# First version of a hand-synchronised gated cross-attention (top-32) and FFN block in raw Bass, software-pipelined over eight 512-token groups

A Trainium2 kernel in raw Bass, reviewed for correctness before it was run.

## The reference

~~~python
import numpy as np
import jax
import jax.numpy as jnp
def _softmax(x, axis=-1):
    return jax.nn.softmax(x, axis=axis)
def _gelu(x):
    return jax.nn.gelu(x, approximate=True)
def _silu(x):
    return jax.nn.silu(x)
def _sigmoid(x):
    return jax.nn.sigmoid(x)
def _layernorm(x, axis=-1, eps=1e-05):
    m = jnp.mean(x, axis=axis, keepdims=True)
    v = jnp.var(x, axis=axis, keepdims=True)
    return (x - m) / jnp.sqrt(v + eps)
def _scatter_add(tgt, idx, src, axis=0):
    return tgt.at[idx].add(src)
def _segment_sum(src, seg, n):
    return jax.ops.segment_sum(src, seg, n)
kernel_name = 'mk_flamingo_gated_d1_seqx_r4_81bc9b'
def setup_inputs(seed: int=0):
    np.random.seed(seed)
    _w = jnp.asarray
    def _rec_inputs():
        import jax
        import jax.numpy as jnp
        _rk = jax.random.key(seed)
        x = 7.22e-05 + 1 * jax.random.normal(jax.random.fold_in(_rk, 1), (4, 1024, 256), jnp.float32)
        _lenS = 1024 - jax.random.randint(jax.random.fold_in(_rk, 7), (4,), 0, max(1, 1024 // 4) + 1, jnp.int32)
        _lenS2 = 154 - jax.random.randint(jax.random.fold_in(_rk, 8), (4,), 0, max(1, 154 // 4) + 1, jnp.int32)
        _ctx_1024P = jax.random.normal(jax.random.fold_in(_rk, 11), (4, 16, 256), jnp.float32)
        _ctx_1024c = jax.random.dirichlet(jax.random.fold_in(_rk, 511), 0.3 * jnp.ones((16,), jnp.float32), (4, 154))
        _ctx_1024t = jnp.einsum('bsk,bkd->bsd', _ctx_1024c, _ctx_1024P)
        _ctx_1024t = _ctx_1024t * jax.lax.rsqrt(jnp.mean(jnp.square(_ctx_1024t)) + 1e-12) * 0.953939
        ctx_1024 = 2.81802e-05 + 1.00001 * (_ctx_1024t + 0.3 * jax.random.normal(jax.random.fold_in(_rk, 611), (4, 154, 256), jnp.float32))
        _g = jax.random.normal(jax.random.fold_in(_rk, 9001), (2, 1), jnp.float32)
        _g = jnp.sign(_g) * jnp.maximum(jnp.abs(_g), 1.0) + (_g == 0) * 1.0
        g_xattn = _g[0]
        g_ffn = _g[1]
        return (x, ctx_1024, g_xattn, g_ffn)
    x, ctx_1024, g_xattn, g_ffn = _rec_inputs()
    def _L0_xattn_setup():
        import jax, jax.numpy as jnp
        import numpy as np
        B, T, S, D = (4, 512, 1024, 256)
        TOP_K = 32
        def _read(query, mem_state, top_k, Wq, bq, Wk, bk, Wv, bv, Wo, bo):
            b, t, d = query.shape
            s = mem_state.shape[1]
            scale = 1.0 / np.sqrt(d)
            q = query @ Wq.T + bq
            k = mem_state @ Wk.T + bk
            v = mem_state @ Wv.T + bv
            scores = jnp.einsum('btd,bsd->bts', q, k) * scale
            if top_k < s:
                vals, idx = jax.lax.top_k(scores, top_k)
                b_ix = jnp.arange(b)[:, None, None]
                t_ix = jnp.arange(t)[None, :, None]
                masked = jnp.full_like(scores, -jnp.inf)
                scores = masked.at[b_ix, t_ix, idx].set(vals)
            attn = jax.nn.softmax(scores, axis=-1)
            ctx = jnp.einsum('bts,bsd->btd', attn, v)
            return ctx @ Wo.T + bo
        key = jax.random.key(seed)
        ks = jax.random.split(key, 12)
        std = 0.02
        inp = {'query': jax.random.normal(ks[0], (B, T, D), dtype=jnp.float32), 'mem_state': jax.random.normal(ks[1], (B, S, D), dtype=jnp.float32), 'top_k': TOP_K, 'Wq': jax.random.normal(ks[2], (D, D), dtype=jnp.float32) * std, 'bq': jnp.zeros((D,), dtype=jnp.float32), 'Wk': jax.random.normal(ks[3], (D, D), dtype=jnp.float32) * std, 'bk': jnp.zeros((D,), dtype=jnp.float32), 'Wv': jax.random.normal(ks[4], (D, D), dtype=jnp.float32) * std, 'bv': jnp.zeros((D,), dtype=jnp.float32), 'Wo': jax.random.normal(ks[5], (D, D), dtype=jnp.float32) * std, 'bo': jnp.zeros((D,), dtype=jnp.float32)}
        return inp
    _L0_xattn_all = _L0_xattn_setup()
    _L0_xattn_in = {k: v for k, v in _L0_xattn_all.items() if k in ('Wq', 'bq', 'Wk', 'bk', 'Wv', 'bv', 'Wo', 'bo')}
    del _L0_xattn_all
    def _L0_ffn_setup():
        import jax, jax.numpy as jnp
        import numpy as np
        HIDDEN = 256
        INTER = 1024
        key = jax.random.key(seed)
        k1, k2, k3, k4, k5 = jax.random.split(key, 5)
        hidden_states = jax.random.normal(k1, (4, 512, HIDDEN), dtype=jnp.float32)
        W1 = jax.random.normal(k2, (HIDDEN, INTER), dtype=jnp.float32) * (1.0 / np.sqrt(HIDDEN))
        b1 = jax.random.normal(k3, (INTER,), dtype=jnp.float32) * 0.02
        W2 = jax.random.normal(k4, (INTER, HIDDEN), dtype=jnp.float32) * (1.0 / np.sqrt(INTER))
        b2 = jax.random.normal(k5, (HIDDEN,), dtype=jnp.float32) * 0.02
        return {'hidden_states': hidden_states, 'W1': W1, 'b1': b1, 'W2': W2, 'b2': b2}
    _L0_ffn_all = _L0_ffn_setup()
    _L0_ffn_in = {k: v for k, v in _L0_ffn_all.items() if k in ('W1', 'b1', 'W2', 'b2')}
    del _L0_ffn_all
    return {'x': x, 'ctx_1024': ctx_1024, 'g_xattn': g_xattn, 'g_ffn': g_ffn, 'L0_xattn_Wq': _L0_xattn_in['Wq'], 'L0_xattn_bq': _L0_xattn_in['bq'], 'L0_xattn_Wk': _L0_xattn_in['Wk'], 'L0_xattn_bk': _L0_xattn_in['bk'], 'L0_xattn_Wv': _L0_xattn_in['Wv'], 'L0_xattn_bv': _L0_xattn_in['bv'], 'L0_xattn_Wo': _L0_xattn_in['Wo'], 'L0_xattn_bo': _L0_xattn_in['bo'], 'L0_ffn_W1': _L0_ffn_in['W1'], 'L0_ffn_b1': _L0_ffn_in['b1'], 'L0_ffn_W2': _L0_ffn_in['W2'], 'L0_ffn_b2': _L0_ffn_in['b2']}
def reference(x, ctx_1024, g_xattn, g_ffn, L0_xattn_Wq, L0_xattn_bq, L0_xattn_Wk, L0_xattn_bk, L0_xattn_Wv, L0_xattn_bv, L0_xattn_Wo, L0_xattn_bo, L0_ffn_W1, L0_ffn_b1, L0_ffn_W2, L0_ffn_b2):
    import jax
    import jax.numpy as jnp
    def _L0_xattn_ref(query, mem_state, top_k, Wq, bq, Wk, bk, Wv, bv, Wo, bo):
        import jax, jax.numpy as jnp
        import numpy as np
        B, T, S, D = (4, 512, 1024, 256)
        TOP_K = 32
        def _read(query, mem_state, top_k, Wq, bq, Wk, bk, Wv, bv, Wo, bo):
            b, t, d = query.shape
            s = mem_state.shape[1]
            scale = 1.0 / np.sqrt(d)
            q = query @ Wq.T + bq
            k = mem_state @ Wk.T + bk
            v = mem_state @ Wv.T + bv
            scores = jnp.einsum('btd,bsd->bts', q, k) * scale
            if top_k < s:
                vals, idx = jax.lax.top_k(scores, top_k)
                b_ix = jnp.arange(b)[:, None, None]
                t_ix = jnp.arange(t)[None, :, None]
                masked = jnp.full_like(scores, -jnp.inf)
                scores = masked.at[b_ix, t_ix, idx].set(vals)
            attn = jax.nn.softmax(scores, axis=-1)
            ctx = jnp.einsum('bts,bsd->btd', attn, v)
            return ctx @ Wo.T + bo
        return _read(query, mem_state, top_k, Wq, bq, Wk, bk, Wv, bv, Wo, bo)
    def _L0_ffn_ref(hidden_states, W1, b1, W2, b2):
        import jax, jax.numpy as jnp
        import numpy as np
        HIDDEN = 256
        INTER = 1024
        h = jax.nn.relu(jnp.einsum('bsh,hi->bsi', hidden_states, W1) + b1)
        return jnp.einsum('bsi,ih->bsh', h, W2) + b2
    x = x + jnp.tanh(g_xattn[0]) * _L0_xattn_ref(_layernorm(x, axis=-1), ctx_1024, 32, L0_xattn_Wq, L0_xattn_bq, L0_xattn_Wk, L0_xattn_bk, L0_xattn_Wv, L0_xattn_bv, L0_xattn_Wo, L0_xattn_bo)
    x = x + jnp.tanh(g_ffn[0]) * _L0_ffn_ref(_layernorm(x, axis=-1), L0_ffn_W1, L0_ffn_b1, L0_ffn_W2, L0_ffn_b2)
    return x
_drawn_inputs = setup_inputs
def setup_inputs(seed=0):
    import zlib
    import numpy as np
    out = dict(_drawn_inputs(seed))
    spreads = {'L0_xattn_bq': (0.0, 0.727),
     'L0_xattn_bk': (0.0, 0.8),
     'L0_xattn_bv': (0.0, 0.306),
     'L0_xattn_bo': (0.0, 0.1)}
    factors = {'L0_ffn_b1': 5.14, 'L0_ffn_b2': 3.7}
    for name, (base, spread) in spreads.items():
        noise = np.random.default_rng([zlib.crc32(name.encode()), seed]).standard_normal(out[name].shape)
        drawn = base * np.exp(spread * noise) if base else spread * noise
        out[name] = jnp.asarray(drawn.astype(out[name].dtype))
    for name, factor in factors.items():
        out[name] = (out[name] * factor).astype(out[name].dtype)
    return out
~~~

## The kernel

A first version; none has passed the check yet.

The kernel folds Wq/Wk into one key projection and Wv/Wo/tanh into one value projection. It then runs LayerNorm, top-32 attention and a ReLU FFN over eight groups of 512 tokens, with the FFN of one group overlapping the attention of the next. Float32 accuracy is kept by splitting operands into float32r high and low parts and summing three products. Every cross-engine dependency is ordered by a named counting semaphore. The prologue's weight buffers share SBUF with the FFN's later work buffers.

~~~python
import concourse.bass as bass
from concourse import mybir
from contextlib import ExitStack
B, T, S, D, F = 4, 1024, 154, 256, 1024
P = 128
TILES = 4
GROUP = TILES * P
GROUPS = B * T // GROUP
PER_BATCH = T // GROUP
KD = D // P
KF = F // P
SR = S - P
TOPK = 32
ROUNDS = TOPK // 8
STEPS = 4 * ROUNDS + 1
SCALE = float(D) ** -0.5
EPS = 1e-5
TAKEN = -3.4e38
HALF = B * S // 2
def gated_block(nc, x, w_qk, ctx_t, w_vo, small, w1, w2, out):
    f32, f32r = mybir.dt.float32, mybir.dt.float32r
    ALU, ACT = mybir.AluOpType, mybir.ActivationFunctionType
    stack = ExitStack()
    with stack:
        def sb(name, shape, dt=f32):
            return stack.enter_context(nc.sbuf_tensor(name, shape, dt))
        def bank(name):
            return stack.enter_context(nc.psum_tensor(name, [P, 512], f32))
        def sem(name):
            return stack.enter_context(nc.semaphore(name))
        with ExitStack() as early:
            def sb_early(name, shape, dt=f32):
                return early.enter_context(nc.sbuf_tensor(name, shape, dt))
            wqk_in = sb_early("wqk_in", [P, KD, 2 * D + 2])
            ctx_in = sb_early("ctx_in", [P, KD, B * S])
            wvo_in = sb_early("wvo_in", [P, KD, 2 * D + 1])
            bq_wide = sb_early("bq_wide", [P, KD, P])
            bv_wide = sb_early("bv_wide", [P, KD, P])
            wkq = sb_early("wkq", [P, KD, D + 1])
            kbq_wide = sb_early("kbq_wide", [P, KD, P])
            ctx_rest = sb_early("ctx_rest", [P, KD, B, P])
            w1_in = sb_early("w1_in", [P, KD, F])
            w2_in = sb_early("w2_in", [P, KF, D])
        x2b = sb("x2b", [P, TILES, D])
        hid = sb("hid", [P, 2, GROUP])
        hid_hi = sb("hid_hi", [P, KF, GROUP], f32r)
        hid_lo = sb("hid_lo", [P, KF, GROUP], f32r)
        x_all = sb("x_all", [P, GROUPS, TILES * D])
        small_in = sb("small_in", [P, 2 + KF + 2 * D])
        wk, wq = wqk_in[:, :, 0:D], wqk_in[:, :, D:2 * D]
        bq, bk = wqk_in[:, :, 2 * D:2 * D + 1], wqk_in[:, :, 2 * D + 1:2 * D + 2]
        wv, wo_t, bv = wvo_in[:, :, 0:D], wvo_in[:, :, D:2 * D], wvo_in[:, :, 2 * D:2 * D + 1]
        b1 = small_in[:, 2:2 + KF]
        bo = small_in[:, 2 + KF:2 + KF + D]
        b2 = small_in[:, 2 + KF + D:2 + KF + 2 * D]
        ident = sb("ident", [P, P])
        ones = sb("ones", [P, P])
        ones_r = sb("ones_r", [P, P], f32r)
        row0 = sb("row0", [P, P])
        neg_half = sb("neg_half", [P, TILES])
        tanh_g = sb("tanh_g", [P, 2])
        key_bias = sb("key_bias", [P, KD + 1])
        keys_hi = sb("keys_hi", [P, KD, B * S], f32r)
        keys_lo = sb("keys_lo", [P, KD, B * S], f32r)
        sbias_hi = sb("sbias_hi", [P, B * S], f32r)
        sbias = sb("sbias", [P, B * S], f32r)
        wvo = sb("wvo", [P, KD, D])
        vo_bias = sb("vo_bias", [P, D])
        values = sb("values", [P, 2, 2, D])
        vals_hi = sb("vals_hi", [P, B, D], f32r)
        vals_lo = sb("vals_lo", [P, B, D], f32r)
        vals_rest = sb("vals_rest", [P, B, D], f32r)
        w1_hi = sb("w1_hi", [P, KD, F], f32r)
        w1_lo = sb("w1_lo", [P, KD, F], f32r)
        w2_hi = sb("w2_hi", [P, KF, D], f32r)
        w2_lo = sb("w2_lo", [P, KF, D], f32r)
        b2_pair = sb("b2_pair", [P, 2, D])
        stats1 = sb("stats1", [P, TILES, 6])
        mv1 = sb("mv1", [P, TILES, 2])
        norm1 = sb("norm1", [P, 4, TILES])
        xn = sb("xn", [P, TILES, D])
        xnt_hi = sb("xnt_hi", [P, KD, GROUP], f32r)
        xnt_lo = sb("xnt_lo", [P, KD, GROUP], f32r)
        top = sb("top", [P, TILES, TOPK])
        neg_max = sb("neg_max", [P, TILES])
        left = sb("left", [P, TILES, S])
        probs = sb("probs", [P, TILES, S])
        picked = sb("picked", [P, TILES, 2 * P])
        denom = sb("denom", [P, TILES])
        inv_denom = sb("inv_denom", [P, TILES])
        pt_hi = sb("pt_hi", [P, 2, 2 * P], f32r)
        pt_lo = sb("pt_lo", [P, 2 * P], f32r)
        x2 = sb("x2", [P, TILES, D])
        stats2 = sb("stats2", [P, TILES, 6])
        mv2 = sb("mv2", [P, TILES, 2])
        norm2 = sb("norm2", [P, 3, TILES])
        x2n = sb("x2n", [P, TILES, D])
        x2nt_hi = sb("x2nt_hi", [P, KD, GROUP], f32r)
        x2nt_lo = sb("x2nt_lo", [P, KD, GROUP], f32r)
        y = sb("y", [P, TILES, D])
        z_ps = [bank("z_ps0"), bank("z_ps1")]
        tr_ps = [bank("tr_ps0"), bank("tr_ps1")]
        sc_ps = [bank("sc_ps0"), bank("sc_ps1")]
        y_ps = [bank("y_ps0"), bank("y_ps1")]
        qk_loaded, ctx_loaded, vo_loaded, small_loaded = sem("qk_loaded"), sem("ctx_loaded"), sem("vo_loaded"), sem("small_loaded")
        w1_loaded, w2_loaded, x_loaded = sem("w1_loaded"), sem("w2_loaded"), sem("x_loaded")
        zeroed = sem("zeroed")
        consts_made = sem("consts_made")
        tanh_made = sem("tanh_made")
        wide_made = sem("wide_made")
        wkq_ps_made, wkq_made, kbq_made = sem("wkq_ps_made"), sem("wkq_made"), sem("kbq_made")
        bias_ps_made, bias_made = sem("bias_ps_made"), sem("bias_made")
        keys_ps_made, keys_hi_made, keys_lo_made = sem("keys_ps_made"), sem("keys_hi_made"), sem("keys_lo_made")
        sbias_ps_made, sbias_hi_made, sbias_made = sem("sbias_ps_made"), sem("sbias_hi_made"), sem("sbias_made")
        rest_made = sem("rest_made")
        wvo_ps_made, wvo_made = sem("wvo_ps_made"), sem("wvo_made")
        vals_ps_made, vals_read, vals_lo_made = sem("vals_ps_made"), sem("vals_read"), sem("vals_lo_made")
        w1_hi_made, w2_hi_made, ffn_lo_made, b2_made = sem("w1_hi_made"), sem("w2_hi_made"), sem("ffn_lo_made"), sem("b2_made")
        stats1_step, norm1_step, xn_made = sem("stats1_step"), sem("norm1_step"), sem("xn_made")
        xnt_ps_made, xnt_hi_made, xnt_lo_made = sem("xnt_ps_made"), sem("xnt_hi_made"), sem("xnt_lo_made")
        scores_made, topk_step, probs_made = sem("scores_made"), sem("topk_step"), sem("probs_made")
        picked_made, rest_copied, inv_made = sem("picked_made"), sem("rest_copied"), sem("inv_made")
        pt_ps_made, pt_hi_made, pt_lo_made, att_made = sem("pt_ps_made"), sem("pt_hi_made"), sem("pt_lo_made"), sem("att_made")
        x2_made, stats2_step, norm2_step, x2n_made = sem("x2_made"), sem("stats2_step"), sem("norm2_step"), sem("x2n_made")
        x2nt_ps_made, x2nt_hi_made, x2nt_lo_made = sem("x2nt_ps_made"), sem("x2nt_hi_made"), sem("x2nt_lo_made")
        z_made, hid_made, hid_hi_made, hid_lo_made = sem("z_made"), sem("hid_made"), sem("hid_hi_made"), sem("hid_lo_made")
        x2b_made, ffn_made, y_made, y_stored = sem("x2b_made"), sem("ffn_made"), sem("y_made"), sem("y_stored")
        vector_waited, scalar_waited, pool_waited = sem("vector_waited"), sem("scalar_waited"), sem("pool_waited")
        def wait(eng, s, count):
            if not isinstance(count, int) or count > 0:
                eng.wait_ge(s, count)
        def apart(eng, waited, index):
            if not isinstance(index, int):
                eng.sem_inc(waited, 1)
        def sweep(eng, turn):
            turn(None, None, 0)
            turn(0, None, 1)
            with eng.Fori(1, GROUPS - 1) as i:
                turn(i, i - 1, i + 1)
            turn(GROUPS - 1, GROUPS - 2, None)
            turn(None, GROUPS - 1, None)
        block = stack.enter_context(nc.Block())
        @block.sync
        def _(sp):
            sp.dma_start(wqk_in[:], w_qk).then_inc(qk_loaded, 16)
            sp.dma_start(x_all[:, 0, :], x[0]).then_inc(x_loaded, 16)
            sp.dma_start(wvo_in[:], w_vo).then_inc(vo_loaded, 16)
            sp.wait_ge(x_loaded, 16)
            sp.dma_start(x_all[:, 1, :], x[1]).then_inc(x_loaded, 16)
            sp.dma_start(w1_in[:], w1).then_inc(w1_loaded, 16)
            sp.dma_start(w2_in[:], w2).then_inc(w2_loaded, 16)
            with sp.Fori(2, GROUPS) as i:
                sp.wait_ge(x_loaded, 16 * i)
                sp.dma_start(x_all[:, bass.ds(i, 1), :], x[bass.ds(i, 1)].rearrange("a p n -> p a n")).then_inc(x_loaded, 16)
            with sp.Fori(0, GROUPS) as i:
                sp.wait_ge(y_made, 2 * i + 2)
                sp.dma_start(out[bass.ds(i, 1)].rearrange("a p n -> p a n"),
                             y[:].rearrange("p j d -> p (j d)").unsqueeze(1)).then_inc(y_stored, 16)
            sp.wait_ge(y_stored, 16 * GROUPS)
        @block.tensor
        def _(pe):
            mm = pe.matmul
            def fold_keys():
                wait(pe, qk_loaded, 16)
                for m in range(KD):
                    for k in range(KD):
                        last = mm(z_ps[m][:, 0:D + 1], wk[:, k, m * P:(m + 1) * P], wqk_in[:, k, D:2 * D + 1],
                                  start=k == 0, stop=k == KD - 1)
                    last.then_inc(wkq_ps_made, 1)
                for m in range(KD):
                    for k in range(KD):
                        mm(y_ps[0][:, m:m + 1], wq[:, k, m * P:(m + 1) * P], bk[:, k, :], start=k == 0, stop=k == KD - 1)
                wait(pe, wide_made, 1)
                for k in range(KD):
                    last = mm(y_ps[0][:, KD:KD + 1], bq_wide[:, k, :], bk[:, k, :], start=k == 0, stop=k == KD - 1)
                last.then_inc(bias_ps_made, 1)
                wait(pe, ctx_loaded, 16)
                for m in range(KD):
                    for h in range(2):
                        dst = (sc_ps, tr_ps)[h][m]
                        for k in range(KD):
                            wait(pe, wkq_made, k + 1)
                            last = mm(dst[:, 0:HALF], wkq[:, k, m * P:(m + 1) * P], ctx_in[:, k, h * HALF:(h + 1) * HALF],
                                      start=k == 0, stop=k == KD - 1)
                        last.then_inc(keys_ps_made, 1)
                wait(pe, kbq_made, 2)
                for h in range(2):
                    for k in range(KD):
                        last = mm(z_ps[h][:, 0:HALF], kbq_wide[:, k, :], ctx_in[:, k, h * HALF:(h + 1) * HALF],
                                  start=k == 0, stop=k == KD - 1)
                    last.then_inc(sbias_ps_made, 1)
            def fold_values():
                wait(pe, vo_loaded, 16)
                wait(pe, sbias_made, 4)
                for m in range(KD):
                    for k in range(KD):
                        last = mm(z_ps[m][:, 0:D], wv[:, k, m * P:(m + 1) * P], wo_t[:, k, :], start=k == 0, stop=k == KD - 1)
                    last.then_inc(wvo_ps_made, 1)
                wait(pe, wide_made, 2)
                wait(pe, small_loaded, 16)
                wait(pe, bias_made, 1)
                for k in range(KD):
                    mm(y_ps[0][:, 0:D], bv_wide[:, k, :], wo_t[:, k, :], start=k == 0, stop=False)
                mm(y_ps[0][:, 0:D], row0[:], bo, start=False, stop=True).then_inc(wvo_ps_made, 1)
                wait(pe, rest_made, 3)
                wait(pe, wvo_made, 3)
                for n in range(2 * B):
                    b = n // 2
                    wait(pe, vals_read, 2 * (n - 1))
                    dst = z_ps[n % 2][:, 0:D]
                    for k in range(KD):
                        rows = ctx_rest[:, k, b, :] if n % 2 else ctx_in[:, k, b * S:b * S + P]
                        mm(dst, rows, wvo[:, k, :], start=k == 0, stop=False)
                    mm(dst, row0[:], vo_bias[:], start=False, stop=True).then_inc(vals_ps_made, 1)
            def transpose_xn(a, p):
                wait(pe, xn_made, TILES * a + 2 * p + 2)
                wait(pe, x2nt_lo_made, 2 * (a - 1) + p + 1)
                for k in range(KD):
                    for t in range(2):
                        last = pe.transpose(tr_ps[p][:, (2 * k + t) * P:(2 * k + t + 1) * P],
                                            xn[:, 2 * p + t, k * P:(k + 1) * P], ident[:])
                last.then_inc(xnt_ps_made, 1)
            def scores(a, j):
                wait(pe, xnt_lo_made, 2 * a + j // 2 + 1)
                wait(pe, probs_made, TILES * a + j - 1)
                at = (a // PER_BATCH) * S
                rows = slice(j * P, (j + 1) * P)
                dst = sc_ps[j % 2][:, 0:S]
                mm(dst, ones_r[:], sbias[:, bass.ds(at, S)], start=True, stop=False)
                for k in range(KD):
                    mm(dst, xnt_hi[:, k, rows], keys_hi[:, k, bass.ds(at, S)], start=False, stop=False)
                    mm(dst, xnt_hi[:, k, rows], keys_lo[:, k, bass.ds(at, S)], start=False, stop=False)
                    last = mm(dst, xnt_lo[:, k, rows], keys_hi[:, k, bass.ds(at, S)], start=False, stop=k == KD - 1)
                last.then_inc(scores_made, 1)
            def transpose_picked(a, p):
                wait(pe, rest_copied, 2 * a + p + 1)
                wait(pe, xnt_lo_made, 2 * a + p + 1)
                for c in range(2):
                    for t in range(2):
                        last = pe.transpose(tr_ps[p][:, (2 * c + t) * P:(2 * c + t + 1) * P],
                                            picked[:, 2 * p + t, c * P:(c + 1) * P], ident[:])
                last.then_inc(pt_ps_made, 1)
            def attend(a, p):
                wait(pe, pt_lo_made, 4 * a + 2 * p + 2)
                if p == 0:
                    wait(pe, y_made, 2 * (a - 1))
                else:
                    wait(pe, x2_made, TILES * a + 2)
                b = a // PER_BATCH
                for t in range(2):
                    dst = y_ps[0][:, t * D:(t + 1) * D]
                    rows = slice(t * P, (t + 1) * P)
                    hi, lo, rest = (v[:, bass.ds(b, 1), :].rearrange("p o d -> p (o d)") for v in (vals_hi, vals_lo, vals_rest))
                    mm(dst, pt_hi[:, 0, rows], hi, start=True, stop=False)
                    mm(dst, pt_hi[:, 0, rows], lo, start=False, stop=False)
                    mm(dst, pt_lo[:, rows], hi, start=False, stop=False)
                    last = mm(dst, pt_hi[:, 1, rows], rest, start=False, stop=True)
                last.then_inc(att_made, 1)
            def transpose_x2n(a, p):
                wait(pe, x2n_made, TILES * a + 2 * p + 2)
                wait(pe, pt_lo_made, 4 * a + 2 * p + 2)
                for k in range(KD):
                    for t in range(2):
                        last = pe.transpose(tr_ps[p][:, (2 * k + t) * P:(2 * k + t + 1) * P],
                                            x2n[:, 2 * p + t, k * P:(k + 1) * P], ident[:])
                last.then_inc(x2nt_ps_made, 1)
            def ffn_in(g, c):
                if c == 0:
                    wait(pe, x2nt_lo_made, 2 * g + 2)
                wait(pe, hid_hi_made, KF * g + c - 1)
                dst = z_ps[c % 2]
                cols = slice(c * P, (c + 1) * P)
                for k in range(KD):
                    mm(dst[:], w1_hi[:, k, cols], x2nt_hi[:, k, :], start=k == 0, stop=False)
                    mm(dst[:], w1_hi[:, k, cols], x2nt_lo[:, k, :], start=False, stop=False)
                    last = mm(dst[:], w1_lo[:, k, cols], x2nt_hi[:, k, :], start=False, stop=k == KD - 1)
                last.then_inc(z_made, 1)
            def ffn_out(a, g, j):
                dst = y_ps[1 - j // 2][:, (j % 2) * D:(j % 2 + 1) * D]
                rows = slice(j * P, (j + 1) * P)
                if j == 0:
                    wait(pe, y_made, 2 * g - 1)
                    wait(pe, hid_hi_made, KF * (g + 1))
                if j == 2:
                    wait(pe, x2_made, TILES * (g + 1 if a is None else a + 1))
                    wait(pe, y_made, 2 * g)
                for c in range(KF):
                    mm(dst, hid_hi[:, c, rows], w2_hi[:, c, :], start=c == 0, stop=False)
                    mm(dst, hid_hi[:, c, rows], w2_lo[:, c, :], start=False, stop=False)
                if j == 0:
                    wait(pe, hid_lo_made, KF * (g + 1))
                for c in range(KF):
                    last = mm(dst, hid_lo[:, c, rows], w2_hi[:, c, :], start=False, stop=c == KF - 1)
                if j % 2:
                    last.then_inc(ffn_made, 1)
            def turn(a, g, n):
                if a is not None:
                    transpose_xn(a, 0)
                    transpose_xn(a, 1)
                if g is not None:
                    if isinstance(g, int):
                        pass
                    ffn_in(g, 0)
                if a is not None:
                    scores(a, 0)
                    scores(a, 1)
                if g is not None:
                    ffn_in(g, 1)
                    ffn_in(g, 2)
                if a is not None:
                    scores(a, 2)
                    scores(a, 3)
                    if g is None:
                        fold_values()
                if g is not None:
                    ffn_in(g, 3)
                    ffn_in(g, 4)
                if a is not None:
                    transpose_picked(a, 0)
                if g is not None:
                    ffn_in(g, 5)
                    ffn_in(g, 6)
                if a is not None:
                    if g is None:
                        wait(pe, vals_lo_made, 2 * B)
                    attend(a, 0)
                if g is not None:
                    ffn_in(g, 7)
                if a is not None:
                    transpose_picked(a, 1)
                if g is not None:
                    ffn_out(a, g, 0)
                if a is not None:
                    attend(a, 1)
                if g is not None:
                    ffn_out(a, g, 1)
                if a is not None:
                    transpose_x2n(a, 0)
                if g is not None:
                    ffn_out(a, g, 2)
                    ffn_out(a, g, 3)
                if a is not None:
                    transpose_x2n(a, 1)
                    if g is None:
                        wait(pe, ffn_lo_made, 2)
            fold_keys()
            wait(pe, consts_made, 2)
            wait(pe, sbias_made, 4)
            wait(pe, keys_lo_made, 4)
            sweep(pe, turn)
        @block.scalar
        def _(act):
            func = act.activation
            act.dma_start(small_in[:], small).then_inc(small_loaded, 16)
            act.dma_start(ctx_in[:], ctx_t).then_inc(ctx_loaded, 16)
            def fold_keys():
                wait(act, small_loaded, 16)
                func(tanh_g[:], small_in[:, 0:2], ACT.Tanh).then_inc(tanh_made, 1)
                wait(act, bias_made, 1)
                for m in range(KD):
                    for h in range(2):
                        wait(act, keys_ps_made, 2 * m + h + 1)
                        func(keys_hi[:, m, h * HALF:(h + 1) * HALF], (sc_ps, tr_ps)[h][m][:, 0:HALF], ACT.Identity,
                             bias=key_bias[:, m:m + 1]).then_inc(keys_hi_made, 1)
                for h in range(2):
                    wait(act, sbias_ps_made, h + 1)
                    func(sbias_hi[:, h * HALF:(h + 1) * HALF], z_ps[h][:, 0:HALF], ACT.Identity,
                         bias=key_bias[:, KD:KD + 1]).then_inc(sbias_hi_made, 1)
            def fold_wvo():
                wait(act, tanh_made, 1)
                for m in range(KD):
                    wait(act, wvo_ps_made, m + 1)
                    func(wvo[:, m, :], z_ps[m][:, 0:D], ACT.Identity, scale=tanh_g[:, 0:1]).then_inc(wvo_made, 1)
                wait(act, wvo_ps_made, 3)
                func(vo_bias[:], y_ps[0][:, 0:D], ACT.Identity, scale=tanh_g[:, 0:1]).then_inc(wvo_made, 1)
            def split_values(n):
                b = n // 2
                wait(act, vals_ps_made, n + 1)
                wait(act, vals_lo_made, n - 3)
                func(values[:, n % 2, b % 2, :], z_ps[n % 2][:, 0:D], ACT.Copy).then_inc(vals_read, 1)
                hi = vals_rest if n % 2 else vals_hi
                func(hi[:, b, :], z_ps[n % 2][:, 0:D], ACT.Copy).then_inc(vals_read, 1)
            def split_ffn_weights():
                wait(act, w1_loaded, 16)
                func(w1_hi[:], w1_in[:], ACT.Copy).then_inc(w1_hi_made, 1)
                wait(act, w2_loaded, 16)
                func(w2_hi[:], w2_in[:], ACT.Identity, scale=tanh_g[:, 1:2]).then_inc(w2_hi_made, 1)
                func(w2_in[:], w2_in[:], ACT.Identity, scale=tanh_g[:, 1:2]).then_inc(w2_hi_made, 1)
            def normalise_x(n):
                wait(act, norm1_step, 4 * (n + 1))
                wait(act, xnt_ps_made, 2 * n)
                apart(act, scalar_waited, n)
                for j in range(TILES):
                    rows = x_all[:, bass.ds(n, 1), j * D:(j + 1) * D].rearrange("p o d -> p (o d)")
                    func(xn[:, j, :], rows, ACT.Identity, scale=norm1[:, 2, j:j + 1],
                         bias=norm1[:, 3, j:j + 1]).then_inc(xn_made, 1)
            def xnt_to_hi(a, p):
                wait(act, xnt_ps_made, 2 * a + p + 1)
                func(xnt_hi[:, :, 2 * p * P:2 * (p + 1) * P], tr_ps[p][:].rearrange("p (k c) -> p k c", k=KD),
                     ACT.Copy).then_inc(xnt_hi_made, 1)
            def exps(a, p):
                for t in range(2):
                    j = 2 * p + t
                    wait(act, topk_step, (2 * a + p) * STEPS + 4 + t)
                    func(probs[:, j, :], sc_ps[t][:, 0:S], ACT.Exp, bias=neg_max[:, j:j + 1], scale=SCALE).then_inc(probs_made, 1)
            def copy_rest(a, p):
                wait(act, picked_made, TILES * a + 2 * p + 2)
                rest = picked[:, 2 * p:2 * p + 2, P:2 * P].rearrange("p j (r c) -> p j r c", c=32)
                func(rest[:, :, 1:3, 0:SR], rest[:, :, 0:1, 0:SR].to_broadcast([P, 2, 2, SR]), ACT.Copy).then_inc(rest_copied, 1)
            def pt_to_hi(a, p):
                wait(act, pt_ps_made, 2 * a + p + 1)
                wait(act, att_made, 2 * a + p)
                func(pt_hi[:], tr_ps[p][:].rearrange("p (k c) -> p k c", k=2), ACT.Copy).then_inc(pt_hi_made, 1)
            def x2nt_to_hi(a, p):
                wait(act, x2nt_ps_made, 2 * a + p + 1)
                func(x2nt_hi[:, :, 2 * p * P:2 * (p + 1) * P], tr_ps[p][:].rearrange("p (k c) -> p k c", k=KD),
                     ACT.Copy).then_inc(x2nt_hi_made, 1)
            def relu(g, c):
                wait(act, z_made, KF * g + c + 1)
                wait(act, hid_lo_made, KF * g + c - 1)
                func(hid[:, c % 2, :], z_ps[c % 2][:], ACT.Relu, bias=b1[:, c:c + 1]).then_inc(hid_made, 1)
                func(hid_hi[:, c, :], z_ps[c % 2][:], ACT.Relu, bias=b1[:, c:c + 1]).then_inc(hid_hi_made, 1)
            def turn(a, g, n):
                if a is not None:
                    xnt_to_hi(a, 0)
                    xnt_to_hi(a, 1)
                if g is not None:
                    relu(g, 0)
                if a is not None:
                    exps(a, 0)
                    if g is None:
                        fold_wvo()
                        split_values(0)
                        split_values(1)
                if g is not None:
                    relu(g, 1)
                    relu(g, 2)
                    relu(g, 3)
                if a is not None:
                    copy_rest(a, 0)
                    exps(a, 1)
                    if g is None:
                        for n_out in range(2, 2 * B):
                            split_values(n_out)
                if g is not None:
                    relu(g, 4)
                if a is not None:
                    pt_to_hi(a, 0)
                if g is not None:
                    relu(g, 5)
                    relu(g, 6)
                    relu(g, 7)
                if a is not None:
                    copy_rest(a, 1)
                    if g is None:
                        split_ffn_weights()
                    pt_to_hi(a, 1)
                if n is not None:
                    normalise_x(n)
                if a is not None:
                    x2nt_to_hi(a, 0)
                    x2nt_to_hi(a, 1)
            fold_keys()
            sweep(act, turn)
        @block.vector
        def _(dve):
            def fold_keys():
                nc.vector.memset(ones[:], 1.0).then_inc(zeroed, 1)
                nc.vector.memset(sbias[:].bitcast(f32), 0.0).then_inc(zeroed, 1)
                nc.vector.memset(picked[:], 0.0).then_inc(zeroed, 1)
                wait(dve, zeroed, 3)
                nc.vector.tensor_copy(ones_r[:], ones[:])
                wait(dve, qk_loaded, 16)
                for k in range(KD):
                    last = nc.vector.tensor_scalar(bq_wide[:, k, :], ones[:], bq[:, k, :], None, ALU.mult)
                last.then_inc(wide_made, 1)
                for m in range(KD):
                    wait(dve, wkq_ps_made, m + 1)
                    nc.vector.tensor_copy(wkq[:, m, :], z_ps[m][:, 0:D + 1]).then_inc(wkq_made, 1)
                for m in range(KD):
                    wait(dve, wkq_made, m + 1)
                    nc.vector.tensor_scalar(kbq_wide[:, m, :], ones[:], wkq[:, m, D:D + 1], None, ALU.mult).then_inc(kbq_made, 1)
                wait(dve, bias_ps_made, 1)
                nc.vector.tensor_copy(key_bias[:], y_ps[0][:, 0:KD + 1]).then_inc(bias_made, 1)
                wait(dve, bias_made, 1)
                for m in range(KD):
                    for h in range(2):
                        wait(dve, keys_hi_made, 2 * m + h + 1)
                        cols = slice(h * HALF, (h + 1) * HALF)
                        nc.vector.scalar_tensor_tensor(keys_lo[:, m, cols], (sc_ps, tr_ps)[h][m][:, 0:HALF], key_bias[:, m:m + 1],
                                                       keys_hi[:, m, cols], ALU.add, ALU.subtract).then_inc(keys_lo_made, 1)
                for h in range(2):
                    cols = slice(h * HALF, (h + 1) * HALF)
                    wait(dve, sbias_hi_made, h + 1)
                    nc.vector.tensor_copy(sbias[0:1, cols], sbias_hi[0:1, cols]).then_inc(sbias_made, 1)
                    nc.vector.scalar_tensor_tensor(sbias[32:33, cols], z_ps[h][32:33, 0:HALF], key_bias[32:33, KD:KD + 1],
                                                   sbias_hi[32:33, cols], ALU.add, ALU.subtract).then_inc(sbias_made, 1)
                wait(dve, vo_loaded, 16)
                for k in range(KD):
                    last = nc.vector.tensor_scalar(bv_wide[:, k, :], ones[:], bv[:, k, :], None, ALU.mult)
                last.then_inc(wide_made, 1)
            def stats_x(n):
                wait(dve, x_loaded, 16 * (n + 1))
                wait(dve, norm1_step, 4 * n)
                apart(dve, vector_waited, n)
                for j in range(TILES):
                    rows = x_all[:, bass.ds(n, 1), j * D:(j + 1) * D].rearrange("p o d -> p (o d)")
                    nc.vector.bn_stats(stats1[:, j, :], rows).then_inc(stats1_step, 1)
                for j in range(TILES):
                    wait(dve, stats1_step, 2 * TILES * n + j + 1)
                    apart(dve, vector_waited, n)
                    nc.vector.bn_aggr(mv1[:, j, :], stats1[:, j, :]).then_inc(stats1_step, 1)
            def xnt_to_lo(a, p):
                wait(dve, xnt_hi_made, 2 * a + p + 1)
                cols = slice(2 * p * P, 2 * (p + 1) * P)
                nc.vector.tensor_tensor(xnt_lo[:, :, cols], tr_ps[p][:].rearrange("p (k c) -> p k c", k=KD),
                                        xnt_hi[:, :, cols], ALU.subtract).then_inc(xnt_lo_made, 1)
            def topk_round(a, p, r):
                done = (2 * a + p) * STEPS
                at = 0 if r == 0 else 4 * r + 1
                for t in range(2):
                    j = 2 * p + t
                    if r == 0:
                        wait(dve, scores_made, TILES * a + j + 1)
                    else:
                        wait(dve, topk_step, done + at - 1 + t)
                    apart(dve, vector_waited, a)
                    nc.vector.max(top[:, j, 8 * r:8 * r + 8], sc_ps[t][:, 0:S] if r == 0 else left[:, j, :]).then_inc(topk_step, 1)
                if r == 0:
                    wait(dve, topk_step, done + 2)
                    nc.vector.tensor_scalar(neg_max[:, 2 * p:2 * p + 2], top[:, 2 * p:2 * p + 2, 0], -SCALE, None,
                                            ALU.mult).then_inc(topk_step, 1)
                for t in range(2):
                    j = 2 * p + t
                    wait(dve, topk_step, done + at + 1 + t)
                    apart(dve, vector_waited, a)
                    nc.vector.match_replace(left[:, j, :], top[:, j, 8 * r:8 * r + 8], sc_ps[t][:, 0:S] if r == 0 else left[:, j, :],
                                            TAKEN).then_inc(topk_step, 1)
            def pick(a, p):
                for t in range(2):
                    j = 2 * p + t
                    wait(dve, topk_step, (2 * a + p) * STEPS + STEPS - 1 + t)
                    wait(dve, probs_made, TILES * a + j + 1)
                    nc.vector.scalar_tensor_tensor(picked[:, j, 0:S], left[:, j, :], TAKEN, probs[:, j, :], ALU.is_equal, ALU.mult,
                                                   accum_out=denom[:, j:j + 1]).then_inc(picked_made, 1)
            def invert(a, p):
                wait(dve, picked_made, TILES * a + 2 * p + 2)
                nc.vector.reciprocal(inv_denom[:, 2 * p:2 * p + 2], denom[:, 2 * p:2 * p + 2]).then_inc(inv_made, 1)
            def pt_to_lo(a, p):
                wait(dve, pt_hi_made, 2 * a + p + 1)
                nc.vector.tensor_tensor(pt_lo[:], tr_ps[p][:, 0:2 * P], pt_hi[:, 0, :], ALU.subtract).then_inc(pt_lo_made, 1)
                nc.vector.tensor_tensor(pt_hi[32:64, 1, :], tr_ps[p][32:64, 2 * P:4 * P], pt_hi[32:64, 1, :],
                                        ALU.subtract).then_inc(pt_lo_made, 1)
            def residual(a, p):
                wait(dve, att_made, 2 * a + p + 1)
                wait(dve, inv_made, 2 * a + p + 1)
                wait(dve, x2b_made, 2 * (a - 1) + p + 1)
                apart(dve, vector_waited, a)
                for t in range(2):
                    j = 2 * p + t
                    rows = x_all[:, bass.ds(a, 1), j * D:(j + 1) * D].rearrange("p o d -> p (o d)")
                    nc.vector.scalar_tensor_tensor(x2[:, j, :], y_ps[0][:, t * D:(t + 1) * D], inv_denom[:, j:j + 1], rows,
                                                   ALU.mult, ALU.add).then_inc(x2_made, 1)
                for t in range(2):
                    j = 2 * p + t
                    wait(dve, x2_made, TILES * a + j + 1)
                    nc.vector.bn_stats(stats2[:, j, :], x2[:, j, :]).then_inc(stats2_step, 1)
                for t in range(2):
                    j = 2 * p + t
                    wait(dve, stats2_step, 2 * TILES * a + 4 * p + t + 1)
                    apart(dve, vector_waited, a)
                    nc.vector.bn_aggr(mv2[:, j, :], stats2[:, j, :]).then_inc(stats2_step, 1)
            def x2nt_to_lo(a, p):
                wait(dve, x2nt_hi_made, 2 * a + p + 1)
                cols = slice(2 * p * P, 2 * (p + 1) * P)
                nc.vector.tensor_tensor(x2nt_lo[:, :, cols], tr_ps[p][:].rearrange("p (k c) -> p k c", k=KD),
                                        x2nt_hi[:, :, cols], ALU.subtract).then_inc(x2nt_lo_made, 1)
            def output(g, p):
                wait(dve, ffn_made, 2 * g + p + 1)
                wait(dve, x2b_made, 2 * g + 2)
                wait(dve, y_stored, 16 * g)
                nc.vector.tensor_tensor(y[:, 2 * p:2 * p + 2, :], y_ps[1 - p][:].rearrange("p (j d) -> p j d", j=2),
                                        x2b[:, 2 * p:2 * p + 2, :], ALU.add).then_inc(y_made, 1)
            def turn(a, g, n):
                if a is not None:
                    xnt_to_lo(a, 0)
                    xnt_to_lo(a, 1)
                    for r in range(ROUNDS):
                        topk_round(a, 0, r)
                    pick(a, 0)
                    invert(a, 0)
                    topk_round(a, 1, 0)
                    topk_round(a, 1, 1)
                    pt_to_lo(a, 0)
                    topk_round(a, 1, 2)
                    topk_round(a, 1, 3)
                    pick(a, 1)
                    invert(a, 1)
                    residual(a, 0)
                    pt_to_lo(a, 1)
                if n is not None:
                    stats_x(n)
                if a is not None and g is None:
                    residual(a, 1)
                    x2nt_to_lo(a, 0)
                    x2nt_to_lo(a, 1)
                elif a is not None:
                    residual(a, 1)
                    output(g, 0)
                    x2nt_to_lo(a, 0)
                    output(g, 1)
                    x2nt_to_lo(a, 1)
                elif g is not None:
                    output(g, 0)
                    output(g, 1)
            fold_keys()
            sweep(dve, turn)
        @block.gpsimd
        def _(pool):
            def prepare():
                nc.gpsimd.memset(ident[:], 0.0).then_inc(zeroed, 1)
                nc.gpsimd.memset(row0[:], 0.0).then_inc(zeroed, 1)
                nc.gpsimd.memset(ctx_rest[:], 0.0).then_inc(zeroed, 1)
                nc.gpsimd.memset(neg_half[:], -0.5).then_inc(zeroed, 1)
                wait(pool, zeroed, 7)
                nc.gpsimd.affine_select(out=ident[:], in_=ident[:], compare_op=ALU.not_equal, fill=1.0, base=0,
                                        pattern=[[-1, P]], channel_multiplier=1).then_inc(consts_made, 1)
                nc.gpsimd.memset(row0[0:1, :], 1.0).then_inc(consts_made, 1)
                wait(pool, ctx_loaded, 16)
                by_batch = ctx_in[:].rearrange("p k (b s) -> p k b s", b=B)
                for r in range(3):
                    for k in range(KD):
                        last = nc.gpsimd.tensor_copy(ctx_rest[:, k, :, 32 * r:32 * r + SR], by_batch[:, k, :, P:S])
                    last.then_inc(rest_made, 1)
            def values_to_lo(n):
                wait(pool, vals_read, 2 * n + 2)
                b = n // 2
                if n % 2:
                    nc.gpsimd.tensor_tensor(vals_rest[64:96, b, :], values[64:96, 1, b % 2, :], vals_rest[64:96, b, :],
                                            ALU.subtract).then_inc(vals_lo_made, 1)
                else:
                    nc.gpsimd.tensor_tensor(vals_lo[:, b, :], values[:, 0, b % 2, :], vals_hi[:, b, :],
                                            ALU.subtract).then_inc(vals_lo_made, 1)
            def split_ffn_weights():
                wait(pool, tanh_made, 1)
                nc.gpsimd.tensor_scalar(b2_pair[:, 0, :], b2, tanh_g[:, 1:2], None, ALU.mult).then_inc(b2_made, 1)
                nc.gpsimd.tensor_scalar(b2_pair[:, 1, :], b2, tanh_g[:, 1:2], None, ALU.mult).then_inc(b2_made, 1)
                wait(pool, w1_hi_made, 1)
                nc.gpsimd.tensor_tensor(w1_lo[:], w1_in[:], w1_hi[:], ALU.subtract).then_inc(ffn_lo_made, 1)
                wait(pool, w2_hi_made, 2)
                nc.gpsimd.tensor_tensor(w2_lo[:], w2_in[:], w2_hi[:], ALU.subtract).then_inc(ffn_lo_made, 1)
            def rstd_x(n):
                wait(pool, stats1_step, 2 * TILES * (n + 1))
                wait(pool, xn_made, TILES * n)
                apart(pool, pool_waited, n)
                nc.gpsimd.tensor_scalar(norm1[:, 0, :], mv1[:, :, 1], EPS, 1.0, ALU.add, ALU.mult).then_inc(norm1_step, 1)
                nc.gpsimd.tensor_scalar(norm1[:, 1, :], mv1[:, :, 0], -1.0, 0.0, ALU.mult, ALU.add).then_inc(norm1_step, 1)
                wait(pool, norm1_step, 4 * n + 1)
                nc.gpsimd.tensor_tensor(norm1[:, 2, :], norm1[:, 0, :], neg_half[:], ALU.pow).then_inc(norm1_step, 1)
                wait(pool, norm1_step, 4 * n + 3)
                nc.gpsimd.tensor_tensor(norm1[:, 3, :], norm1[:, 1, :], norm1[:, 2, :], ALU.mult).then_inc(norm1_step, 1)
            def normalise_x2(a, p):
                cols = slice(2 * p, 2 * p + 2)
                wait(pool, stats2_step, 2 * TILES * a + 4 * p + 4)
                apart(pool, pool_waited, a)
                nc.gpsimd.tensor_scalar(norm2[:, 0, cols], mv2[:, cols, 1], EPS, 1.0, ALU.add, ALU.mult).then_inc(norm2_step, 1)
                nc.gpsimd.tensor_scalar(norm2[:, 1, cols], mv2[:, cols, 0], -1.0, 0.0, ALU.mult, ALU.add).then_inc(norm2_step, 1)
                wait(pool, norm2_step, 6 * a + 3 * p + 1)
                nc.gpsimd.tensor_tensor(norm2[:, 2, cols], norm2[:, 0, cols], neg_half[:, 0:2], ALU.pow).then_inc(norm2_step, 1)
                wait(pool, norm2_step, 6 * a + 3 * p + 3)
                wait(pool, x2nt_ps_made, 2 * (a - 1) + p + 1)
                apart(pool, pool_waited, a)
                for t in range(2):
                    j = 2 * p + t
                    nc.gpsimd.tensor_scalar(x2n[:, j, :], x2[:, j, :], norm2[:, 1, j:j + 1], norm2[:, 2, j:j + 1],
                                            ALU.add, ALU.mult).then_inc(x2n_made, 1)
            def add_b2(g):
                for p in range(2):
                    wait(pool, y_made, 2 * (g - 1) + p + 1)
                    wait(pool, x2_made, TILES * g + 2 * p + 2)
                    pair = slice(2 * p, 2 * p + 2)
                    nc.gpsimd.tensor_tensor(x2b[:, pair, :], x2[:, pair, :], b2_pair[:], ALU.add).then_inc(x2b_made, 1)
            def hid_to_lo(g, c):
                wait(pool, hid_hi_made, KF * g + c + 1)
                wait(pool, hid_made, KF * g + c + 1)
                wait(pool, ffn_made, 2 * g)
                nc.gpsimd.tensor_tensor(hid_lo[:, c, :], hid[:, c % 2, :], hid_hi[:, c, :], ALU.subtract).then_inc(hid_lo_made, 1)
            def turn(a, g, n):
                if a is not None and g is None:
                    for n_out in range(2 * B):
                        values_to_lo(n_out)
                    split_ffn_weights()
                if g is not None:
                    add_b2(g)
                    for c in range(KF):
                        hid_to_lo(g, c)
                if n is not None and a is None:
                    rstd_x(n)
                if a is not None:
                    normalise_x2(a, 0)
                    if n is not None:
                        rstd_x(n)
                    normalise_x2(a, 1)
            prepare()
            sweep(pool, turn)
def kernel(x, ctx_1024, g_xattn, g_ffn, L0_xattn_Wq, L0_xattn_bq, L0_xattn_Wk, L0_xattn_bk, L0_xattn_Wv, L0_xattn_bv,
           L0_xattn_Wo, L0_xattn_bo, L0_ffn_W1, L0_ffn_b1, L0_ffn_W2, L0_ffn_b2):
    import numpy as np
    import concourse.bacc as bacc
    from concourse.bass_utils import run_bass_kernel_spmd
    def by_partition(a):
        a = np.asarray(a)
        return a.reshape(-1, P, a.shape[-1]).transpose(1, 0, 2)
    def column(v):
        return by_partition(np.asarray(v)[:, None])
    def everywhere(v):
        v = np.asarray(v)
        return np.broadcast_to(v, (P, v.size))
    ctx_rows = np.asarray(ctx_1024).reshape(B * S, D)
    arrays = {
        "x": np.asarray(x).reshape(GROUPS, P, TILES * D),
        "w_qk": np.concatenate([by_partition(L0_xattn_Wk), by_partition(L0_xattn_Wq), column(L0_xattn_bq), column(L0_xattn_bk)], axis=2),
        "ctx_t": by_partition(ctx_rows.T),
        "w_vo": np.concatenate([by_partition(L0_xattn_Wv), by_partition(np.asarray(L0_xattn_Wo).T), column(L0_xattn_bv)], axis=2),
        "small": np.concatenate([everywhere(g_xattn), everywhere(g_ffn), np.asarray(L0_ffn_b1).reshape(KF, P).T,
                                 everywhere(L0_xattn_bo), everywhere(L0_ffn_b2)], axis=1),
        "w1": by_partition(L0_ffn_W1),
        "w2": by_partition(L0_ffn_W2),
    }
    arrays = {k: np.ascontiguousarray(v) for k, v in arrays.items()}
    nc = bacc.Bacc("TRN2", target_bir_lowering=False, num_devices=1)
    args = [nc.dram_tensor(k, v.shape, mybir.dt.float32, kind="ExternalInput").ap() for k, v in arrays.items()]
    out = nc.dram_tensor("out", (GROUPS, P, TILES * D), mybir.dt.float32, kind="ExternalOutput").ap()
    gated_block(nc, *args, out)
    r = run_bass_kernel_spmd(nc, [arrays], core_ids=[0])
    return r.results[0]["out"].reshape(B, T, D)
~~~

## The check

The check is the build for the chip, then a run in the instruction-level simulator with its race detector on. The run must end, and the outputs must be finite and agree with the reference within bounds. The ways it can end:

A. it passes
B. a data race: two accesses to the same memory (SBUF, PSUM or DRAM) that nothing orders, a PSUM bank conflict among them
C. a semaphore race: a wait that different increments can meet, or an increment or clear that is not ordered with a wait and can change what the wait sees
D. deadlock or hang: instructions wait on each other for ever, whether the build finds the cycle, the simulator stops, or the run times out
E. NaN or inf turns up in an output or on the way
F. wrong values: finite, but they differ from the reference by more than the check allows
G. a read of memory that was never written or still holds another tile's data, or an access out of bounds
H. the build refuses the kernel: no space, an operand or instruction that the hardware rules do not allow, or a check of the builder such as low-precision accumulation
I. the chip stops the program with an error

## The review, before the run

**Space.** The early buffers take about 38.8 KB. `x2b`, `hid`, `hid_hi` and `hid_lo` (40,960 B) cover them. The total is about 192.7 KB per partition, eight PSUM banks and 66 semaphores, so it fits.

**Aliasing of early buffers.** `add_b2(0)` waits for `x2_made`, which follows `attend(0, 0)` and so every PE read in `fold_keys`. The first `hid` write follows `z_made`. PE's `wait(pe, ffn_lo_made, 2)` comes before that, and it covers the Pool and ACT reads of `w1_in` and `w2_in`. Safe.

**PSUM banks.**
- `sc_ps`: `exps` waits for step `4 + t`, which is match_replace of tile t. PE reuses the bank after `TILES * a + j - 1` exps. Safe.
- `tr_ps`: the chain xn, picked, x2n is gated by `xnt_lo_made`, `pt_lo_made` and `x2nt_lo_made`. Safe.
- `y_ps[0]`: `attend(a, 0)` waits for `2 * (a - 1)` of `y_made`, which is the last `output(a-2, 1)`. Safe.
- `z_ps`: reuse after `KF * g + c - 1` of `hid_hi_made`. Safe.

**Counts.** Top-k takes 5 + 4·3 = 17 = `STEPS` increments per pair, and `pick` waits for 16 and 17. `stats1_step` has 8 per group, `norm1_step` 4 and `norm2_step` 6. All match. `x_loaded` is shared by several DMAs, but SP waits for each before issuing the next. `values` slots are reused after `n - 3`, which is the right count. No cycle was found across the five engine orders.

**Numerics.** The key fold, the bias terms, the three-copy layout of the 26 remaining keys (hi·hi, lo·hi, hi·lo), `row0` and the tanh scaling all agree with the reference. `picked` padding is zeroed.

**Least trusted place: `zeroed`.** It is the only semaphore that two engines increment. Vector issues three memsets (`ones`, `sbias`, `picked`), each with `.then_inc(zeroed, 1)`. Pool issues four (`ident`, `row0`, `ctx_rest`, `neg_half`) on the same semaphore.

Pool waits for 7, the sum of all increments, so that wait has one meaning. Vector does `wait(dve, zeroed, 3)` and then `nc.vector.tensor_copy(ones_r[:], ones[:])`. Nothing orders Pool's memsets against that wait.

The value 3 can come from Vector's own three memsets. It can also come from `ident`, `row0` and `ctx_rest` alone, or from one Vector and two Pool increments. In the all-Pool case the wait says nothing about `ones` having landed. The Trainium skill's VectorE page says that a same-engine read after write is not made safe by the pipeline drain, so the wait is needed and must name the right increments.

The same ambiguous wait also guards the later `ones` reads for `bq_wide`. Waiting for 7, or giving each engine its own semaphore, would remove the ambiguity. This happens in the first instructions of the run, before any other hazard can show.

**Second doubt.** Inside `Fori(1, GROUPS - 1)` the first trip has g = 0 as a register expression. The helper's `count > 0` test therefore does not drop `KF * g + c - 1` = -1 (PE and ACT), `2 * g - 1` = -1 (PE) or `2 * (g - 1) + p + 1` = -1 (Pool). If register waits compare unsigned, these hang. If signed, they pass at once.

**Third doubt.** Build rules could refuse the float32r operand `sbias`, whose zeros come from a memset through `bitcast(f32)`, or `ALU.pow` on Pool.

Chances: A 6%, B 10%, C 65%, D 8%, E 1%, F 2%, G 1%, H 6%, I 1%.

Forecast: C

## The result

The version failed with a semaphore race.

~~~text
SemaphoreRace: DVE (I-1354) waits for semaphore $107 zeroed >= 3, which can be met by Pool (I-2043) (incremented it to 1), Pool (I-2044) (incremented it to 2), DVE (I-1350) (incremented it to 3) and also by DVE (I-1350) (incremented it to 3), DVE (I-1351) (incremented it to 5), DVE (I-1352) (incremented it to 7): on hardware the wait may pass after either.
~~~

## The repair

A later version passed the same check. Against the failing version:

~~~diff
--- before.py
+++ after.py
@@ -104,7 +104,7 @@
         y_ps = [bank("y_ps0"), bank("y_ps1")]
         qk_loaded, ctx_loaded, vo_loaded, small_loaded = sem("qk_loaded"), sem("ctx_loaded"), sem("vo_loaded"), sem("small_loaded")
         w1_loaded, w2_loaded, x_loaded = sem("w1_loaded"), sem("w2_loaded"), sem("x_loaded")
-        zeroed = sem("zeroed")
+        vector_zeroed, pool_zeroed = sem("vector_zeroed"), sem("pool_zeroed")
         consts_made = sem("consts_made")
         tanh_made = sem("tanh_made")
         wide_made = sem("wide_made")
@@ -135,7 +135,8 @@
         def sweep(eng, turn):
             turn(None, None, 0)
             turn(0, None, 1)
-            with eng.Fori(1, GROUPS - 1) as i:
+            turn(1, 0, 2)
+            with eng.Fori(2, GROUPS - 1) as i:
                 turn(i, i - 1, i + 1)
             turn(GROUPS - 1, GROUPS - 2, None)
             turn(None, GROUPS - 1, None)
@@ -465,10 +466,10 @@
         @block.vector
         def _(dve):
             def fold_keys():
-                nc.vector.memset(ones[:], 1.0).then_inc(zeroed, 1)
-                nc.vector.memset(sbias[:].bitcast(f32), 0.0).then_inc(zeroed, 1)
-                nc.vector.memset(picked[:], 0.0).then_inc(zeroed, 1)
-                wait(dve, zeroed, 3)
+                nc.vector.memset(ones[:], 1.0).then_inc(vector_zeroed, 1)
+                nc.vector.memset(sbias[:].bitcast(f32), 0.0).then_inc(vector_zeroed, 1)
+                nc.vector.memset(picked[:], 0.0).then_inc(vector_zeroed, 1)
+                wait(dve, vector_zeroed, 3)
                 nc.vector.tensor_copy(ones_r[:], ones[:])
                 wait(dve, qk_loaded, 16)
                 for k in range(KD):
@@ -618,11 +619,11 @@
         @block.gpsimd
         def _(pool):
             def prepare():
-                nc.gpsimd.memset(ident[:], 0.0).then_inc(zeroed, 1)
-                nc.gpsimd.memset(row0[:], 0.0).then_inc(zeroed, 1)
-                nc.gpsimd.memset(ctx_rest[:], 0.0).then_inc(zeroed, 1)
-                nc.gpsimd.memset(neg_half[:], -0.5).then_inc(zeroed, 1)
-                wait(pool, zeroed, 7)
+                nc.gpsimd.memset(ident[:], 0.0).then_inc(pool_zeroed, 1)
+                nc.gpsimd.memset(row0[:], 0.0).then_inc(pool_zeroed, 1)
+                nc.gpsimd.memset(ctx_rest[:], 0.0).then_inc(pool_zeroed, 1)
+                nc.gpsimd.memset(neg_half[:], -0.5).then_inc(pool_zeroed, 1)
+                wait(pool, pool_zeroed, 4)
                 nc.gpsimd.affine_select(out=ident[:], in_=ident[:], compare_op=ALU.not_equal, fill=1.0, base=0,
                                         pattern=[[-1, P]], channel_multiplier=1).then_inc(consts_made, 1)
                 nc.gpsimd.memset(row0[0:1, :], 1.0).then_inc(consts_made, 1)
@@ -634,6 +635,7 @@
                     last.then_inc(rest_made, 1)
             def values_to_lo(n):
                 wait(pool, vals_read, 2 * n + 2)
+                wait(pool, vals_lo_made, n)
                 b = n // 2
                 if n % 2:
                     nc.gpsimd.tensor_tensor(vals_rest[64:96, b, :], values[64:96, 1, b % 2, :], vals_rest[64:96, b, :],
@@ -643,6 +645,7 @@
                                             ALU.subtract).then_inc(vals_lo_made, 1)
             def split_ffn_weights():
                 wait(pool, tanh_made, 1)
+                wait(pool, vals_lo_made, 2 * B)
                 nc.gpsimd.tensor_scalar(b2_pair[:, 0, :], b2, tanh_g[:, 1:2], None, ALU.mult).then_inc(b2_made, 1)
                 nc.gpsimd.tensor_scalar(b2_pair[:, 1, :], b2, tanh_g[:, 1:2], None, ALU.mult).then_inc(b2_made, 1)
                 wait(pool, w1_hi_made, 1)
~~~

## Which parts matter

Each of these was run through the same check:

- only the part of the repair at lines 138 to 138 (from `with eng.Fori(1, GROUPS - 1) as i:`) of the failing version: failed with a semaphore race, as before
- only the part of the repair at lines 637 to 637 (from `b = n // 2`) of the failing version: failed with a semaphore race, as before
- only the part of the repair at lines 646 to 646 (from `nc.gpsimd.tensor_scalar(b2_pair[:, 0, :], b2, tanh_g[:, 1:2], None, AL`) of the failing version: failed with a semaphore race, as before
- the repair without its part at lines 637 to 637 (from `b = n // 2`) of the failing version: failed with a data race ("RaceCondition: Serialization hazard (Pool instruction with Q7 core 4 reading SBUF partitions 64-79 then Pool instruction with Q7 core 0 reading SBUF partitions 64-79): the earlier instruction is Pool instruction #22 and engine Pool is only synchronized with Pool instructions through #21 when the current instruction issues; two Q7 cores both reading, or both writing, the same 16 SBUF partitions at the same time can corrupt data and hang the Pool engine (seen on trn2 hardware). Make the Pool engine wait for the earlier instruction's completion before it is")
- the repair without its part at lines 646 to 646 (from `nc.gpsimd.tensor_scalar(b2_pair[:, 0, :], b2, tanh_g[:, 1:2], None, AL`) of the failing version: failed with a data race ("RaceCondition: Serialization hazard (Pool instruction with Q7 core 0 reading SBUF partitions 64-79 then Pool instruction with Q7 core 4 reading SBUF partitions 64-79): the earlier instruction is Pool instruction #29 and engine Pool is only synchronized with Pool instructions through #28 when the current instruction issues; two Q7 cores both reading, or both writing, the same 16 SBUF partitions at the same time can corrupt data and hang the Pool engine (seen on trn2 hardware). Make the Pool engine wait for the earlier instruction's completion before it is")

## Why

**The cause.** `zeroed` had producers on two engines. Vector increments it three times, on the memsets of `ones`, `sbias` and `picked`. Pool increments it four times, on `ident`, `row0`, `ctx_rest` and `neg_half`. Vector then issues `wait(dve, zeroed, 3)` and reads the first memset's output: `nc.vector.tensor_copy(ones_r[:], ones[:])`.

Three was meant to count Vector's own memsets, but the total is seven and nothing orders Pool's four against this wait. Any three increments meet it.

**How the message arises.** The tool gives Pool the values 1 and 2, and Vector 3, 5 and 7. There are seven increments, so the values 4 and 6 are Pool's other two, by subtraction. The simulated order was therefore Pool, Pool, Vector, Pool, Vector, Pool, Vector.

In that order the count reached 3 after one Vector memset, before the other two had finished. The second set in the message is Vector's own three increments (I-1350, I-1351, I-1352), the ones the code meant. Both sets satisfy `zeroed >= 3`, so the wait does not say which memory has been written. Pool's `wait(pool, zeroed, 7)` needs every increment and has one meaning.

**What removes it.** The repair splits the semaphore into `vector_zeroed` and `pool_zeroed`, with `wait(dve, vector_zeroed, 3)` and `wait(pool, pool_zeroed, 4)`. Each count is now the full total of one engine's increments. That is a cure: each wait now has one meaning, and it covers the writes that the code after it needs.

The runs support this. Each of the other three parts, applied alone, failed "with a semaphore race, as before". The two runs that kept the split and dropped one Pool wait got past this error. The split alone was not run.

**The two Pool waits.** `wait(pool, vals_lo_made, n)` and `wait(pool, vals_lo_made, 2 * B)` have nothing to do with `zeroed`. They remove a second fault that the first one hid. Without either wait the check reports a serialization hazard: Q7 cores 0 and 4 both reading partitions 64-79 in two Pool instructions, with no wait between them for the earlier one's completion.

The code shows where. Even `n` in `values_to_lo` works on all 128 partitions. Odd `n` works on `vals_rest[64:96, b, :]`. The only wait between them is on `vals_read`, which ACT increments, and the only Pool count that ACT waits for in `split_values` is `vals_lo_made` at `n - 3`. So nothing makes Pool wait for its own preceding instruction.

After the last odd `n`, `split_ffn_weights` waits only for `tanh_made` before a full-width `tensor_scalar`. Both waits are needed, as the runs decide.

**The loop change.** Peeling `turn(1, 0, 2)` and starting at `eng.Fori(2, GROUPS - 1)` does not touch `zeroed`. In the failing version the first loop trip has `g = 0`, so `KF * g + c - 1` at `c = 0` and `2 * g - 1` are -1 as expressions. The helper's `count > 0` test cannot drop those. After the change `g` is 1 on the first trip, so those counts are 7 and 1.

No run kept the rest of the repair without this part. Whether it was needed, and how a negative register count would behave, is not settled.

## On a chip

The tool says that "on hardware the wait may pass after either", so the intended order is not guaranteed on the chip. Actual harm is not shown: the Trainium skill's VectorE page reports stale same-engine reads without a semaphore but says one intervening Vector instruction removed them, and in this code the `sbias` and `picked` memsets stand between the `ones` memset and its read. The hidden Pool fault is the more dangerous one, since its message says such overlaps "can corrupt data and hang the Pool engine (seen on trn2 hardware)".

## The review in hindsight

The forecast was right, and so was the reason. The deciding step was to list the incrementing engines of each semaphore, which left `zeroed` as "the only semaphore that two engines increment", and then to set Vector's wait for 3 against a total of 7. One of its examples, "one Vector and two Pool increments", is the first of the two sets that the tool printed.

There are two real flaws. The review rested the danger on a stale read of `ones`, without weighing the two Vector memsets that lie between the write and the read.

It also missed the Pool hazard that was next in line. It checked `values` slot reuse ("reused after `n - 3`, which is the right count") but not whether two consecutive Pool instructions over different partition ranges had a wait between them for the earlier one's completion. `vals_rest[64:96, b, :]` next to the full-width `vals_lo[:, b, :]`, with only an ACT-driven wait between, would have shown it.

The second doubt, over the counts of -1 on the first loop trip, matches a place that the repair changed. No run shows whether it would have failed.

## What to carry to other kernels

For every semaphore, list the engines that increment it. If more than one does, each by 1, and nothing orders them, only a wait for the full total has one meaning; otherwise give each engine its own semaphore.

On Pool, consecutive instructions do not order the Q7 cores against each other, as the Trainium skill's GPSIMD page states. Where the start partition changes from one Pool instruction to the next, wait on the earlier one's own completion, even when both only read the shared partitions.

When the first error is fixed, expect others behind it: this check showed the Pool hazards only once the semaphore race was gone.
